# A change to a kernel

A Trainium2 kernel in raw Bass. Each change is traced through the code before it is run; then its result is given, and at the end why.

## The inputs

From the reference program:

~~~python
kernel_name = 'mk_conv_seq_d4_conv_nhwc512_r4_7338f1'
~~~

The reference program's inputs, by name, type and shape:

~~~text
x: float32 [8, 32, 32, 128]
L0_conv_gn_scale: float32 [128]
L0_conv_gn_bias: float32 [128]
L0_conv_w_qkv: float32 [128, 384]
L0_conv_w_out: float32 [128, 128]
L0_conv_b_out: float32 [128]
L1_conv_t: float32 [8]
L1_conv_gn_scale: float32 [128]
L1_conv_gn_bias: float32 [128]
L1_conv_w_qkv: float32 [128, 384]
L1_conv_b_qkv: float32 [384]
L1_conv_w_out: float32 [128, 128]
L1_conv_b_out: float32 [128]
L2_conv_ln_g: float32 [128]
L2_conv_ln_b: float32 [128]
L2_conv_Wq: float32 [128, 128]
L2_conv_bq: float32 [128]
L2_conv_Wk: float32 [128, 128]
L2_conv_bk: float32 [128]
L2_conv_Wv: float32 [128, 128]
L2_conv_bv: float32 [128]
L2_conv_Wp: float32 [128, 128]
L2_conv_bp: float32 [128]
L3_conv_gamma: float32 [128]
L3_conv_beta: float32 [128]
L3_conv_wq: float32 [128, 128]
L3_conv_bq: float32 [128]
L3_conv_wk: float32 [128, 128]
L3_conv_bk: float32 [128]
L3_conv_wv: float32 [128, 128]
L3_conv_bv: float32 [128]
L3_conv_wp: float32 [128, 128]
L3_conv_bp: float32 [128]
~~~

## The kernel

This version passes the check below. Parts that the changes do not touch are left out, as marked.

~~~python
from contextlib import ExitStack
import numpy as np
import concourse.bass as bass
from concourse import mybir
P = 128
IMAGES, TOKENS, CHANNELS = 8, 1024, 128
HEADS, HD = 8, 16
GROUP = 4
KT = TOKENS // P
HALF = TOKENS // 2
QT = KT // 2
LAYERS_WITH_HEADS = 2
HEAD_STAGES = [(0, 0), (0, 1)] + [s for i in range(IMAGES - 2) for s in ((1, i), (0, i + 2))] + [(1, 6), (1, 7)]
FULL_STAGES = [(2, 0), (2, 1)] + [s for i in range(IMAGES - 2) for s in ((3, i), (2, i + 2))] + [(3, 6), (3, 7)]
FULLS_AFTER = {4: 1, 6: 2, 8: 2, 10: 2, 12: 2, 14: 2, 15: 5}
ROUNDS_OF_STAGE = 4
STAGE_SLOTS = KT * ROUNDS_OF_STAGE
ROUNDS = ROUNDS_OF_STAGE * len(HEAD_STAGES)
SLOTS = KT * ROUNDS
TILES = GROUP * KT
PROB_RING = 3
WORK_BANKS = 3
SUMS = 8
HEAD_SCALE = float(HD) ** -0.5
FULL_SCALE = float(CHANNELS) ** -0.5
GN_EPS, LN_EPS = 1e-5, 1e-3
Q_PART = [0, 0, 1]
K_PART = [0, 1, 0]
PARTS = 2
PARTS_RING = 3
STACK = HD * len(Q_PART)
SHIFT = 2
SHIFTS = 2 * SHIFT
ROWS = P // 2
HEAD_PAIRS = HEADS // 2
F32, F32R = mybir.dt.float32, mybir.dt.float32r
ALU = mybir.AluOpType
ACT = mybir.ActivationFunctionType
AX_X = mybir.AxisListType.X
GN_STEPS, LN_STEPS = 8, 8
NO_BANK = ("stats", "apply", "lnstats0", "lnstats1", "lnapply0", "lnapply1")
SMALL = ("gn1", "gn2")
TAKEN_BY_ACT = ("in", "up", "back", "v")
PROJECTIONS = ("k0", "k1", "q0", "q1", "v0", "v1")
SPLIT = ("k0", "k1", "q0", "q1")
NORM = ("stats", "gn1", "gn2", "apply")
def half_of(name):
    return int(name[-1]) if name[-1] in "01" else 0
def kind_of(name):
    return name if name in ("gn1", "gn2") else name.rstrip("01")
class Plan:
    FIRST_TILES = 40
    def __init__(self):
        self.beats, self.head_beat, self.full_beat = [], {}, {}
        n = 0
        for g in range(len(HEAD_STAGES)):
            for s in range(STAGE_SLOTS):
                self.head_beat[g, s] = len(self.beats)
                self.beats.append(("head", STAGE_SLOTS * g + s))
            for _ in range(KT * FULLS_AFTER.get(g, 0)):
                self.full_beat[n] = len(self.beats)
                self.beats.append(("full", n))
                n += 1
        self.full_tiles = n
        self.full_index = {s: k for k, s in enumerate(FULL_STAGES)}
        self.head_index = {s: g for g, s in enumerate(HEAD_STAGES)}
        self.extra, self.available = {}, {}
        self.place_chunks()
        self.tiles = self.place_tiles()
        self.shifted = set()
        self.order = self.first()
        for b in range(len(self.beats)):
            self.order += self.beat(b)
        m = self.full_tiles // 2 - 1
        self.order += self.full_values(2 * m + 1) + [("y", m)]
        self.place_remainders()
        self.count()
    def in_pairs(self, item):
        return item[0] in ("pair", "scores", "turn") or item[0] == "chunk" and item[1] not in NO_BANK + SMALL
    def place_remainders(self):
        for n in reversed(range(len(self.order))):
            if self.order[n][0] != "chunk" or self.order[n][1] not in SPLIT:
                continue
            at, uses = n + 1, 0
            while at < len(self.order) and self.order[at][0] not in ("tile", "write"):
                uses += self.in_pairs(self.order[at])
                if uses == 2:
                    break
                at += 1
            else:
                at += at < len(self.order) and self.order[at][0] == "tile"
            self.order.insert(at, ("rest", *self.order[n][1:]))
    def put(self, beat, *items):
        self.extra.setdefault(beat, []).extend(items)
    def h(self, g, slot):
        return self.head_beat[g, 0] + slot
    def f(self, k, t):
        return self.full_beat[KT * k] + t
    def chain(self, beat, layer, image, names):
        for n in names:
            for m in n.split("+"):
                self.put(beat, ("chunk", m, layer, image))
            beat += 1
        return beat
    def project(self, beat, layer, image, names):
        end = self.chain(beat, layer, image, names)
        if layer < LAYERS_WITH_HEADS:
            g = self.head_index[layer, image]
            at = {}
            for n in names:
                for m in n.split("+"):
                    at[m] = beat
                beat += 1
            for c, n in enumerate(SPLIT):
                self.put(at[n] + 1, ("write", g, c))
                if c % 2:
                    self.put(at[n] + 2, ("read", g, n[0]))
            self.available[g] = at["q1"]
        return end
    def place_chunks(self):
        h, f, put = self.h, self.f, self.put
        one = list(PROJECTIONS)
        two = ["k0+k1+q0+q1", "v0+v1"]
        ln = ["up", "lnstats0", "lnstats1", "lnapply0", "lnapply1", "back"]
        ln_fast = ["up", "lnstats0+lnstats1", "lnapply0+lnapply1", "back"]
        last = IMAGES - 1
        for i in range(IMAGES):
            g0, g1 = self.head_index[0, i], self.head_index[1, i]
            k2, k3 = self.full_index[2, i], self.full_index[3, i]
            if i == 1:
                self.project(h(0, 1), 0, i, one)
            if i >= 2:
                at = h(g0 - 2, {2: 16, 3: 23, 4: 18}.get(i, 14))
                put(at - 3, ("load", i))
                at = self.chain(at, 0, i, ["in", "stats", "gn1", "gn2"])
                self.chain(at + (1 if i == 4 else 0), 0, i, ["apply"])
                self.project(h(g0 - 1, 1), 0, i, one)
            self.chain(h(g0, 28), 0, i, ["out0"])
            self.chain(h(g0 + 1, 4), 0, i, ["out1"])
            late = i in (0, last)
            self.chain(h(g0 + 1, 5 if i == 0 else 7), 1, i, NORM)
            if late:
                self.project(h(g1 - 1, 9 if i == 0 else 11), 1, i, one)
            elif g1 - 2 in FULLS_AFTER:
                self.project(h(g1 - 1, 0) - KT * FULLS_AFTER[g1 - 2] + 3, 1, i, ["k0", "k1", "q0", "q1", "v0+v1"])
            else:
                self.project(h(g1 - 1, 1), 1, i, one)
            self.chain(h(g1, 28), 1, i, ["out0"])
            if i == 0:
                self.chain(h(g1 + 1, 4), 1, i, ["out1"])
            else:
                put(h(g1, 31) + 1, ("chunk", "out1", 1, i))
            if i < 2:
                end = self.chain(h(2 * i + 3, 6 if i == 0 else 1), 2, i, ln)
                self.project(end + 1, 2, i, one)
            elif i < last:
                self.chain(f(k2 - 1, 1), 2, i, ln_fast)
                self.project(h(2 * i + 3, 1), 2, i, one)
            else:
                self.project(self.chain(f(k2 - 1, 1), 2, i, ln_fast), 2, i, two)
            up = ["up", *NORM]
            if i < last - 2:
                at = h(2 * i + 6, 1 if 2 * i + 6 == 14 else 13)
                self.project(self.chain(at, 3, i, up), 3, i, one)
            elif i == last - 2:
                self.project(self.chain(h(15, 13), 3, i, up), 3, i, one)
            else:
                self.project(self.chain(f(k3 - 1, 1), 3, i, ["up", "stats", "gn1+gn2", "apply"]), 3, i, two)
    def place_tiles(self):
        ready = [0] * len(HEAD_STAGES)
        for g, b in self.available.items():
            slots = self.STACK_SLOTS
            while slots > 0:
                slots -= 1 if self.beats[b][0] == "head" else 2
                b += 1
            ready[g] = b
        tiles = [(r, n) for r in range(ROUNDS) for n in range(TILES)]
        ends = len(self.beats)
        time, most, least = [0.0], [self.FIRST_TILES], [self.FIRST_TILES]
        for b, (kind, _) in enumerate(self.beats):
            time.append(time[-1] + (1.0 if kind == "head" else self.FULL_BEAT_WEIGHT))
            most.append(TILES * ROUNDS_OF_STAGE * sum(r <= b for r in ready))
            least.append(0)
        for r in range(1, ROUNDS):
            due, slots = self.head_beat[r // ROUNDS_OF_STAGE, KT * (r % ROUNDS_OF_STAGE)], self.DUE_BEFORE
            while slots > 0 and due > 0:
                due -= 1
                slots -= 1.0 if self.beats[due][0] == "head" else self.FULL_BEAT_WEIGHT
            for b in range(max(due, ready[r // ROUNDS_OF_STAGE] + 5), ends + 1):
                least[b] = max(least[b], TILES * (r + 1))
        least = [min(low, high) for low, high in zip(least, most)]
        done, at = [float(self.FIRST_TILES)], 0
        while at < ends:
            low, high, low_at, high_at, to = -1.0, 1e9, at, at, at
            while to < ends and low <= high:
                to += 1
                span = time[to] - time[at]
                if (least[to] - done[at]) / span >= low:
                    if (least[to] - done[at]) / span > high:
                        to, slope = high_at, high
                        break
                    low, low_at = (least[to] - done[at]) / span, to
                if (most[to] - done[at]) / span <= high:
                    if (most[to] - done[at]) / span < low:
                        to, slope = low_at, low
                        break
                    high, high_at = (most[to] - done[at]) / span, to
            else:
                to, slope = low_at, low
            done += [done[at] + slope * (time[b] - time[at]) for b in range(at + 1, to + 1)]
            at = to
        counts = [int(d + 1e-6) for d in done]
        at = {b: tiles[counts[b]:counts[b + 1]] for b in range(ends)}
        at[-1] = tiles[:self.FIRST_TILES]
        return at
    STACK_SLOTS = 11
    FULL_BEAT_WEIGHT = 1.6
    DUE_BEFORE = 5
    def first(self):
        order = [("load", 0), ("constants",), ("load", 1), ("merge",)]
        for i in range(2):
            order += [("chunk", n, 0, i) for n in ("in", *NORM)]
            if i == 0:
                for n in PROJECTIONS:
                    order.append(("chunk", n, 0, i))
                    if n in SPLIT:
                        order.append(("write", i, SPLIT.index(n)))
                    if n in ("k1", "q1"):
                        order.append(("read", i, n[0]))
                order.append(("biases",))
        return order + sum(self.tiles_of(-1), [])
    def tiles_of(self, b):
        groups = []
        for r, n in self.tiles.get(b, []):
            groups.append([("tile", r, n)])
            if n == 3 and r > 0 and ("shift", r - 1) not in self.shifted:
                groups[-1].append(("shift", r - 1))
                self.shifted.add(groups[-1][-1])
        for r, n in self.tiles.get(b - 1, [])[-1:]:
            if n == TILES - 1 and ("shift", r) not in self.shifted:
                groups[:1] = [(groups[0] if groups else []) + [("shift", r)]]
                self.shifted.add(("shift", r))
        return groups
    PATTERNS = {0: "PCPV", 1: "TPCPV", 2: "TPCTPV", 3: "TPCTPTV", 4: "TPCTTPTV"}
    def beat(self, b):
        kind, n = self.beats[b]
        groups, extra = self.tiles_of(b), list(self.extra.get(b, []))
        kinds = [self.beats[a][0] if 0 <= a < len(self.beats) else None for a in range(b - 2, b + 3)]
        def take(count):
            taken = sum(groups[:count], [])
            del groups[:count]
            return taken
        if kind == "head":
            r, s = n // KT, n % KT
            first, second = kinds[1] == "full", kinds[0] == "full" and kinds[1] == "head"
            own = not first and not second
            pairs = [("pair", 2 * n), ("pair", 2 * n + 1)] if own else []
            values = []
            if first:
                values.append(("y", self.beats[b - 1][1] // 2))
            elif n > 0:
                values.append(("values", n - 1))
                if s == 0:
                    values.append(("outputs", r - 1))
            if s == 3 and r % 4 in (3, 0) and r > 0 and not self.follows_full(n - 3):
                values.append(("back", r - 1))
            order = []
            for step in self.PATTERNS[min(4, len(groups))]:
                if step == "P" and pairs:
                    order.append(pairs.pop(0))
                elif step == "T" and groups:
                    order += groups.pop(0)
                elif step == "V":
                    order += values
                elif step == "C":
                    order += extra
            order += sum(groups, [])
            if kinds[3] == "full":
                m = self.beats[b + 1][1]
                order += [("scores", m), ("values", n), ("outputs", r), ("scores", m + 1)]
                groups = self.tiles_of(b + 1)
                order += take(len(groups) - 2) + [("back", r)] + take(2)
            return order
        if kinds[1] == "head":
            groups = []
        m = n // 2
        order = [("turn", n)]
        if n % 2 and kinds[0] == "full":
            order.append(("y", m - 1))
        order += take(2)
        if kinds[4] == "full":
            order.append(("scores", n + 2))
        elif "head" in kinds[3:]:
            u = self.beats[b + (1 if kinds[3] == "head" else 2)][1]
            order.append(("pair", 2 * u + (1 if kinds[3] == "head" else 0)))
        if kinds[1] == "full":
            order += self.full_values(n - 1)
        order += take(len(groups)) + extra
        if kinds[3] == "head":
            u = self.beats[b + 2][1]
            order += self.full_values(n)[:QT // 2] + [("pair", 2 * u)]
            order += self.full_values(n)[QT // 2:] + [("pair", 2 * u + 1)]
        return order
    def full_values(self, n):
        return [("pv", n // 2, QT * (n % 2) + k) for k in range(QT)]
    def follows_full(self, u):
        b = self.head_beat[u // STAGE_SLOTS, u % STAGE_SLOTS]
        return b > 0 and self.beats[b - 1][0] == "full"
    def count(self):
        self.bank, self.before, held, n = {}, {}, {}, 0
        self.use, self.takes, self.chunks = {}, {}, []
        self.gn, self.ln, self.roots, self.tile_nth = {}, {}, {}, {}
        self.pairs_before, pairs_held = {}, {}
        self.probs_before, probs_held = {}, {}
        self.outs_before, outs_held = {}, None
        self.tmp_before, tmp_held = {}, None
        ring = 0
        self.half, self.rows_first, self.upper = {}, {}, {}
        for item in self.order:
            kind = item[0]
            if kind == "tile":
                self.tile_nth[item] = len(self.tile_nth)
                rows = item[2] % 2
            if kind == "pair":
                self.rows_first[item] = 1 - rows
            if kind in ("tile", "shift") or kind == "chunk" and item[1] in SMALL:
                bank = n % WORK_BANKS
                n += 1
                self.bank[item], self.before[item] = bank, held.get(bank)
                held[bank] = item
            elif self.in_pairs(item):
                self.half[item] = ring % 2
                ring += 1
                self.pairs_before[item] = pairs_held.get(self.half[item])
                pairs_held[self.half[item]] = item
            if kind == "shift" or kind == "chunk" and item[1] not in NO_BANK:
                self.use[item] = len(self.use)
            if kind == "chunk" and item[1] in SPLIT:
                self.upper[item[1:]] = len(self.upper)
            elif kind in ("shift", "rest") or kind == "chunk" and item[1] not in NO_BANK:
                taken = ("chunk", *item[1:]) if kind == "rest" else item
                self.takes[taken] = sum(self.taker(c) == self.taker(item) for c in self.takes)
            if kind == "chunk" and item[1] == "stats":
                self.gn[item[2:]] = len(self.gn)
            if kind == "chunk" and item[1] == "lnstats0":
                self.ln[item[2:]] = len(self.ln)
            if kind == "chunk" and item[1] in ("gn2", "lnstats1"):
                self.roots[item[2:]] = len(self.roots)
        phase = []
        first = {}
        for b, (kind, n) in enumerate(self.beats):
            if kind == "head":
                phase.append(n)
                if b + 1 == len(self.beats) or self.beats[b + 1][0] == "full":
                    for u in phase:
                        first[u] = phase[0]
                    phase = []
        self.prob = {u: (u - first[u] + 2) % PROB_RING for u in first}
        for b, (kind, n) in enumerate(self.beats):
            if kind == "head":
                at = self.prob[n]
                self.probs_before["exp", n] = probs_held.get(at)
                probs_held[at] = ("values", n)
            else:
                if n % 2 == 0:
                    at = 2 - n // 2 % 2
                    self.probs_before["turn", n // 2] = probs_held.get(at)
                    probs_held[at] = ("pv", n // 2)
                if self.beats[b - 1][0] == "head":
                    start, before = n, probs_held.get(0)
                self.probs_before["f_exp", n] = before if n - start < 2 else ("turned", n - 2)
                probs_held[0] = ("turned", n)
        for item in self.order:
            if item[0] == "values" and item[1] % KT == 0:
                self.outs_before["values", item[1] // KT], outs_held = outs_held, ("outputs", item[1] // KT)
            if item[0] == "pv" and item[2] == 0:
                self.outs_before["pv", item[1]], outs_held = outs_held, ("y", item[1])
        for item in self.order:
# ... lines 379 to 387 left out
    def taker(self, item):
        return "act" if item[0] == "chunk" and kind_of(item[1]) in TAKEN_BY_ACT else "dve"
def attention_blocks(nc, x, weights, vectors, averages, out):
    plan = Plan()
    with ExitStack() as ctx:
        def sb(name, shape, dt=F32):
            return ctx.enter_context(nc.sbuf_tensor(name, shape, dt))
        def psum(name, shape, dt=F32):
            return ctx.enter_context(nc.psum_tensor(name, shape, dt))
        def sem(name):
            return ctx.enter_context(nc.semaphore(name))
# ... lines 399 to 412 left out
        k_full = sb("k_full", [P, 2, PARTS, TOKENS], F32R)
# ... lines 414 to 448 left out
        def w_of(layer, n):
            return w[:, (3 * layer + n) * P:(3 * layer + n + 1) * P]
        def w_out(layer, g=0):
            n = 12 + (2 * layer + g if layer < 2 else 2 + layer)
            return w[:, n * P:(n + 1) * P]
        def vec_of(layer, n):
            return vec[:, 5 * layer + n:5 * layer + n + 1]
        pairs = psum("pairs", [P, 2, 2, HALF])
        outs = psum("outs", [P, HALF])
        work = psum("work", [P, WORK_BANKS, HALF])
        scratch = {n: nc.dram_tensor(f"{n}_scratch", [len(Q_PART), HD, 2, HEADS, HALF], F32, kind="Internal").ap()
# ... lines 460 to 481 left out
        upper_ready = sem("upper_ready")
# ... lines 483 to 505 left out
        y_stored = [sem("y0_stored"), sem("y1_stored")]
        def taken(*chunk):
            item = chunk if chunk[0] == "shift" else ("chunk", *chunk)
            return taken_by[plan.taker(item)], plan.takes[item] + 1
        def bank_of(item):
            if item in plan.bank:
                return work[:, plan.bank[item], :]
            both = pairs[:, plan.half[item], :, :]
            return both[:, 0, :] if item[0] == "chunk" and item[1][-1] in "01" else both.rearrange("p a k -> p (a k)")
        def tiles_of(half):
            return slice(QT * half, QT * (half + 1))
        def columns_of(half):
            return slice(HALF * half, HALF * (half + 1))
        def heads_of(r):
            return GROUP // 2 * (r // 2 % 2), r % 2, r // ROUNDS_OF_STAGE % 2
        def h_of(layer, i):
            return h1[:, i % 2, :] if layer == 1 else h[:, :]
        def normed_of(layer, i):
            return tmp_columns if layer == 3 else x0[:, i % 2, :]
        def loaded_image(i):
            return y2[:, 1, :, :] if i == 1 else tmp[:, :, :]
        def image_at(tensor, i):
            return tensor[i].rearrange("(p j) c -> p j c", j=KT)
        def full_stage(n):
            return (n // KT, *FULL_STAGES[n // KT])
        def parts_of(name, layer, i):
            if layer < LAYERS_WITH_HEADS:
                both = parts[:, (4 * plan.head_index[layer, i] + SPLIT.index(name)) % PARTS_RING, :, :]
            else:
                to = q_full if name[0] == "q" else k_full
                both = to[:, plan.full_index[layer, i] % 2, :, columns_of(half_of(name))]
            return both[:, 0, :], both[:, 1, :]
        def bias_of(name, layer):
            return qbias[:, layer:layer + 1] if name[0] == "q" else vec_of(layer, 3)
        def y_done(layer, i, pairs_of_tiles):
            return f_y, QT * plan.full_index[layer, i] + pairs_of_tiles
        def tmp_free(use):
            before = plan.tmp_before[use]
            if before is None:
                return None
            if before[0] == "load":
                return taken("in", 0, before[1])
            if before[0] == "ln":
                return taken("back", 2, before[1])
            return h_ready, plan.gn[3, before[1]] + 1
        with nc.Block() as block:
            @block.sync
            def _(sp):
                def load(i):
                    if i >= 2:
                        sp.wait_ge(*tmp_free(("load", i)))
                    sp.dma_start(loaded_image(i), image_at(x, i)).then_inc(image_loaded[i % 2], 16)
                def write(g, c):
                    n, half, at = SPLIT[c][0], half_of(SPLIT[c]), (4 * g + c) % PARTS_RING
                    sp.wait_ge(*taken(SPLIT[c], *HEAD_STAGES[g]))
                    if g > 0:
                        sp.wait_ge(stacked[n], 32 * g)
                    for b, part in enumerate(K_PART if n == "k" else Q_PART):
                        to = scratch[n][b, :, half, :, :].rearrange("r h t -> h r t")
                        sp.dma_start(to, parts[:, at, part, :].bitcast(F32)).then_inc(parts_out[at], 16)
                def read(g, n):
                    to, first = (ks, 0) if n == "k" else (qs, 2)
                    if g == 0:
                        sp.wait_ge(ones_ready if n == "k" else zeros_ready, 2)
                    if g >= 2:
                        sp.wait_ge(pair_full, 2 * STAGE_SLOTS * (g - 1))
                    for c in range(4 * g + first, 4 * g + first + 2):
                        sp.wait_ge(parts_out[c % PARTS_RING], 48 * (c // PARTS_RING + 1))
                    for half in range(2):
                        rows = to[ROWS * half:ROWS * half + STACK, g % 2, :, :, :].rearrange("r a m t -> r (a m) t")
                        heads = scratch[n].rearrange("b r a (m h) t -> h (b r) (a m) t", h=2)
                        sp.dma_start(rows.bitcast(F32), heads[half]).then_inc(stacked[n], 16)
                def shift(r):
                    first, a, i = heads_of(r)
                    sp.wait_ge(*taken("shift", r))
                    for half in range(2):
                        for j in range(SHIFT):
                            at = ROWS * (half + 1) - SHIFT + j
                            row = qs[at:at + 1, i, a, first:first + GROUP // 2, :]
                            part = shift_parts[TILES // 4 * half:TILES // 4 * (half + 1), j, :]
                            sp.dma_start(row.rearrange("o h (n q) -> o (h n) q", n=QT).bitcast(F32),
                                         part.bitcast(F32)).then_inc(shift_in[r % 2], 16)
                def store(m):
                    k, layer, i = full_stage(2 * m)
                    final = k + 1 == len(FULL_STAGES)
                    if layer != 3 or m % 2 == 0 and not final:
                        return
                    tiles = slice(2 * (m % QT) - (0 if final else 2), 2 * (m % QT) + 2)
                    sp.wait_ge(f_y, m + 1)
                    sp.dma_start(image_at(out, i)[:, tiles, :], y2[:, i % 2, tiles, :]
                                 ).then_inc(y_stored[i % 2], 16)
# ... lines 597 to 623 left out
            def _(pool):
                def inverse_root(layer, i):
                    n = KT if layer == 2 else 1
                    if layer == 2:
                        pool.wait_ge(ln_step, LN_STEPS * plan.ln[layer, i] + 6)
                    else:
                        pool.wait_ge(*taken("gn2", layer, i))
                    nc.gpsimd.tensor_tensor(rstd[:, 0:n], var_eps[:, 0:n], minus_half[:, 0:n],
                                            ALU.pow).then_inc(rstd_ready, 1)
                def scale_outputs(r):
                    g, half = r // 2 % 2, r % 2
                    pool.wait_ge(o_inverse, r + 1)
                    if r >= ROUNDS_OF_STAGE:
                        pool.wait_ge(o_ready, 2 * (r // ROUNDS_OF_STAGE - 1) + half + 1)
                    inv = o_inv[:, :].unsqueeze(2).to_broadcast([P, HALF // 32, HD])
                    nc.gpsimd.tensor_tensor(o_both[:, half, :, HD * g:HD * (g + 1)], o_turn[:, :, 0:HD], inv,
                                            ALU.mult).then_inc(o_scaled, 1)
                def add_bias(layer, i):
                    if layer == 2:
                        pool.wait_ge(ln_step, LN_STEPS * (plan.ln[layer, i] + 1))
                        to = x2tok[:, :, :]
                    else:
                        pool.wait_ge(*taken("up", 3, i))
                        to = y2[:, i % 2, :, :]
                    if plan.full_index[layer, i] == 0:
                        pool.wait_ge(biases_ready, 1)
                    bias = obias_row[:, layer - 2, :].unsqueeze(1).to_broadcast([P, KT, CHANNELS])
                    nc.gpsimd.tensor_tensor(to, to, bias, ALU.add).then_inc(skip_ready, 1)
# ... lines 652 to 667 left out
            def _(act):
                def chunk(item):
# ... lines 670 to 707 left out
                    last.then_inc(taken_by["act"], 1)
                def shift(r):
                    act.wait_ge(bank_full, plan.use["shift", r] + 1)
                    if r > 0:
                        act.wait_ge(shift_in[(r - 1) % 2], 16 * SHIFTS * ((r + 1) // 2))
                    nc.scalar.copy(shift_parts[:, 0, :], bank_of(("shift", r))[0:TILES // 2, 0:P]
                                   ).then_inc(shift_hi, 1)
                def probs_free(use):
                    before = plan.probs_before[use]
                    if before is None:
                        return
                    kind, n = before
                    if kind == "values":
                        act.wait_ge(pv_done, n + 1)
                    elif kind == "turned":
                        act.wait_ge(f_turned, n + 1)
                    elif kind == "pv":
                        act.wait_ge(f_pv, n + 1)
                def exp(t):
                    u, n = t // 2, t % 2
                    if n == 0:
                        probs_free(("exp", u))
                    act.wait_ge(pair_full, t + 1)
                    nc.scalar.activation(probs[:, plan.prob[u], 2 * n:2 * n + 2, :],
                                         pairs[:, plan.half["pair", t], :, :], ACT.Exp,
                                         scale=HEAD_SCALE).then_inc(exp_done, 1)
                def full_exp(n):
                    act.wait_ge(f_max, n + 1)
                    probs_free(("f_exp", n))
                    nc.scalar.activation(p_full[:, n % 2, :], bank_of(("scores", n)), ACT.Exp,
                                         bias=neg_max1[:, n % SUMS:n % SUMS + 1],
                                         accum_out=sum1[:, n % SUMS:n % SUMS + 1]).then_inc(f_exp, 1)
                def full_copy(n):
                    act.wait_ge(f_turned, n + 1)
                    m = n // 2
                    if n % 2 == 0:
                        probs_free(("turn", m))
                    nc.scalar.copy(pT_full[m % 2][:, :, P * (n % 2):P * (n % 2 + 1)],
                                   bank_of(("turn", n)).rearrange("p (k q) -> p k q", q=P)).then_inc(f_copied, 1)
                act.wait_ge(qbias_ready, 4)
                for item in plan.order:
# ... lines 749 to 760 left out
            def _(dve):
                def chunk(item):
# ... lines 763 to 768 left out
                    if kind == "stats":
                        dve.wait_ge(*taken({0: "in", 1: "out1", 3: "up"}[layer], 0 if layer == 1 else layer, i))
                        for t in range(2):
                            nc.vector.bn_stats(stats[:, t, :], normed_of(layer, i)[:, columns_of(t)]
# ... lines 773 to 775 left out
                    elif kind == "gn1":
                        dve.wait_ge(bank_full, plan.use[item] + 1)
                        nc.vector.tensor_copy(gmean[:, :], bank_of(item)[:, 0:1]).then_inc(taken_by["dve"], 1)
                        dve.wait_ge(*taken(name, layer, i))
                        nc.vector.tensor_tensor(dev[:, :], mv[:, 0, 0:1], gmean[:, :], ALU.subtract
                                                ).then_inc(gn_step, 1)
# ... lines 782 to 800 left out
                    elif kind == "lnstats":
                        if half == 0:
                            dve.wait_ge(*taken("up", layer, i))
                        for j in range(QT * half, QT * (half + 1)):
                            last = nc.vector.bn_stats(stats[:, j, :], x2tok[:, j, :])
# ... lines 806 to 822 left out
                    elif kind == "out":
# ... lines 824 to 827 left out
                        nc.vector.scalar_tensor_tensor(x_of[:, i % 2, columns_of(half)], bank_of(item),
                                                       obias[:, layer:layer + 1], x_of[:, i % 2, columns_of(half)],
                                                       ALU.add, ALU.add).then_inc(taken_by["dve"], 1)
                def rest(name, layer, i):
                    upper, to = parts_of(name, layer, i)
                    dve.wait_ge(upper_ready, plan.upper[name, layer, i] + 1)
                    nc.vector.scalar_tensor_tensor(to, bank_of(("chunk", name, layer, i)), bias_of(name, layer),
                                                   upper.bitcast(F32), ALU.add, ALU.subtract
                                                   ).then_inc(taken_by["dve"], 1)
                def shift(r):
                    dve.wait_ge(shift_hi, r + 1)
                    nc.vector.tensor_tensor(shift_parts[:, 1, :], bank_of(("shift", r))[0:TILES // 2, 0:P],
                                            shift_parts[:, 0, :].bitcast(F32), ALU.subtract
                                            ).then_inc(taken_by["dve"], 1)
                def tile_maximum(r, n):
                    t = plan.tile_nth["tile", r, n]
                    dve.wait_ge(tile_full, t + 1)
                    column = TILES // 2 * (n % 2) + n // 2
                    nc.vector.tensor_reduce(part_max[:, r % 2, column:column + 1], bank_of(("tile", r, n)),
                                            AX_X, ALU.max, negate=True).then_inc(tile_max, 1)
                    if n == TILES - 1:
                        dve.wait_ge(tile_max, t + 1)
                        nc.vector.tensor_reduce(neg_max[:, r % 2, :],
                                                part_max[:, r % 2, :].rearrange("p (n a) -> p n a", a=2),
                                                AX_X, ALU.min).then_inc(max_ready, 1)
                def turn_outputs(r):
                    dve.wait_ge(pv_done, KT * (r + 1))
                    if r > 0:
                        dve.wait_ge(o_scaled, r)
                    nc.vector.transpose(o_turn[:, :, :].rearrange("p b c -> p (b c)"), outs[:, :]
                                        ).then_inc(o_turned, 1)
                    dve.wait_ge(o_turned, r + 1)
                    nc.vector.reciprocal(o_inv[:, :], o_turn[:, :, HD]).then_inc(o_inverse, 1)
                def turn_back(r):
                    dve.wait_ge(o_scaled, r + 1)
                    if r > ROUNDS_OF_STAGE:
                        last_out = ("out1", *HEAD_STAGES[r // ROUNDS_OF_STAGE - 1])
                        if r % 2:
                            last_out = ("out0", *HEAD_STAGES[r // ROUNDS_OF_STAGE])
                        dve.wait_ge(bank_full, plan.use["chunk", *last_out] + 1)
                    elif r % 2:
                        dve.wait_ge(bank_full, plan.use["chunk", "out0", *HEAD_STAGES[0]] + 1)
                    nc.vector.transpose(oT[:, :],
                                        o_both[:, r % 2, :, :].rearrange("p b c -> p (b c)")).then_inc(o_ready, 1)
                def full_max(n):
                    dve.wait_ge(f_scores, n + 1)
                    nc.vector.tensor_reduce(neg_max1[:, n % SUMS:n % SUMS + 1],
                                            bank_of(("scores", n)), AX_X, ALU.max, negate=True).then_inc(f_max, 1)
                def full_inverse(n):
                    dve.wait_ge(f_exp, n + 1)
                    nc.vector.reciprocal(inv1[:, n % SUMS:n % SUMS + 1], sum1[:, n % SUMS:n % SUMS + 1]
                                         ).then_inc(f_inv, 1)
# ... lines 880 to 895 left out
                def zeros(half):
                    first = ROWS * half + ROWS // 2
                    nc.vector.memset(q_stack[first:first + ROWS // 2, :].bitcast(F32), 0.0).then_inc(zeros_ready, 1)
# ... lines 899 to 905 left out
                for item in plan.order:
# ... lines 907 to 909 left out
                    elif kind == "biases":
# ... lines 911 to 914 left out
                        for layer in (2, 3):
                            nc.vector.tensor_scalar(w_of(layer, 0), w_of(layer, 0), FULL_SCALE, None, ALU.mult
                                                    ).then_inc(scaled_ready, 1)
                        for n, column in enumerate((22, 23, 14, 19)):
                            nc.vector.tensor_copy(bias_columns[:, n, :],
                                                  vec[:, column:column + 1].to_broadcast([P, P])
# ... lines 921 to 930 left out
                        nc.vector.tensor_copy(w_of(3, 2), outs[:, 2 * P:3 * P]).then_inc(products_kept, 1)
                    elif kind == "tile":
                        tile_maximum(*item[1:])
                    elif kind == "rest":
                        rest(*item[1:])
                    elif kind == "shift":
                        shift(item[1])
                    elif kind == "outputs":
                        turn_outputs(item[1])
                    elif kind == "back":
                        turn_back(item[1])
                    elif kind == "scores":
                        full_max(item[1])
                    elif kind == "turn":
                        full_inverse(item[1])
                    elif kind == "y":
                        full_output(item[1])
            @block.tensor
            def _(pe):
                def wait_for_bank(item):
                    before = plan.before[item]
                    if before is None:
                        return
                    if before[0] == "tile":
                        pe.wait_ge(tile_max, plan.tile_nth[before] + 1)
                    elif before[0] == "shift":
                        pe.wait_ge(*taken(*before))
                    else:
                        pe.wait_ge(*taken(*before[1:]))
                def turn(bank, blocks, source):
                    for n, j in enumerate(blocks):
                        last = nc.tensor.transpose(bank[:, P * n:P * (n + 1)], source(j), ident)
                    return last
                def chunk(item):
                    _, name, layer, i = item
                    if name in NO_BANK:
                        return
                    kind, half = kind_of(name), half_of(name)
                    bank = bank_of(item)
                    if name in SMALL:
                        wait_for_bank(item)
                    else:
                        wait_for_pairs(item)
                    if kind == "in":
                        pe.wait_ge(image_loaded[i % 2], 16 * (i // 2 + 1))
                        last = turn(bank, range(KT), lambda j: loaded_image(i)[:, j, :])
                    elif kind == "up" and layer == 2:
                        pe.wait_ge(*taken("out1", 1, i))
                        last = turn(bank, range(KT), lambda j: h1[:, i % 2, P * j:P * (j + 1)])
                    elif kind == "up":
                        pe.wait_ge(*y_done(2, i, QT))
                        last = turn(bank, range(KT), lambda j: y2[:, i % 2, j, :])
                    elif kind == "back":
                        pe.wait_ge(ln_step, LN_STEPS * (plan.ln[layer, i] + 1))
                        last = turn(bank, range(KT), lambda j: tmp[:, j, :])
                    elif kind == "gn1":
                        pe.wait_ge(gn_step, GN_STEPS * plan.gn[layer, i] + 3)
                        last = nc.tensor.matmul(bank[:, 0:1], group_avg[layer], mv[:, 0, 0:1],
                                                start=True, stop=True)
                    elif kind == "gn2":
                        pe.wait_ge(gn_step, GN_STEPS * plan.gn[layer, i] + 5)
                        last = nc.tensor.matmul(bank[:, 0:1], group_avg[layer], var_in[:, :],
                                                start=True, stop=True)
                    elif kind in ("q", "k", "v"):
                        if layer == 2:
                            pe.wait_ge(*taken("back", 2, i))
                        else:
                            pe.wait_ge(h_ready, plan.gn[layer, i] + 1)
                        if (layer, i) == (0, 0):
                            pe.wait_ge(weights_loaded, 16)
                        if kind == "v":
                            if (layer, i) == (2, 0):
                                pe.wait_ge(products_kept, 2)
                            for j in range(QT):
                                t = QT * half + j
                                last = nc.tensor.matmul(bank[:, P * j:P * (j + 1)],
                                                        h_of(layer, i)[:, P * t:P * (t + 1)], w_of(layer, 2),
                                                        start=True, stop=True)
                        else:
                            if (name, layer, i) == ("q0", 2, 0):
                                pe.wait_ge(scaled_ready, 2)
                            last = nc.tensor.matmul(bank, w_of(layer, "qk".index(kind)),
                                                    h_of(layer, i)[:, columns_of(half)], start=True, stop=True)
                    elif kind == "out":
                        pe.wait_ge(weights_merged, 16 * GROUP)
                        pe.wait_ge(o_ready, 2 * plan.head_index[layer, i] + half + 1)
                        last = nc.tensor.matmul(bank, w_out(layer), oT[:, :], start=True, stop=True)
                    last.then_inc(bank_full, 1)
                def shift(r):
                    wait_for_bank(("shift", r))
                    pe.wait_ge(max_ready, r + 1)
                    nc.tensor.transpose(bank_of(("shift", r))[0:TILES // 2, 0:P], neg_max[:, r % 2, :], ident
                                        ).then_inc(bank_full, 1)
                def score_tile(r, n):
                    first, a, i = heads_of(r)
                    heads, t, keys, half = first + n // (2 * KT), n // 4 % QT, n // 2 % 2, n % 2
                    rows = slice(ROWS * half, ROWS * (half + 1) - SHIFT)
                    if n == 0 and r % ROUNDS_OF_STAGE == 0:
                        for name in "kq":
                            pe.wait_ge(stacked[name], 32 * (r // ROUNDS_OF_STAGE + 1))
                    wait_for_bank(("tile", r, n))
                    nc.tensor.matmul(bank_of(("tile", r, n)), qs[rows, i, a, heads, P * t:P * (t + 1)],
                                     ks[rows, i, keys, heads, :], start=True, stop=True).then_inc(tile_full, 1)
                def wait_for_pairs(item):
                    before = plan.pairs_before[item]
                    if before is None:
                        return
                    if before[0] == "pair":
                        pe.wait_ge(exp_done, before[1] + 1)
                    elif before[0] == "scores":
                        pe.wait_ge(f_exp, before[1] + 1)
                    elif before[0] == "turn":
                        pe.wait_ge(f_copied, before[1] + 1)
                    else:
                        pe.wait_ge(*taken(*before[1:]))
                def pair(t):
                    u, n = t // 2, t % 2
                    r, key = u // KT, u % KT
                    first, a, i = heads_of(r)
                    if key == 0 and n == 0:
                        pe.wait_ge(shift_in[r % 2], 16 * SHIFTS * (r // 2 + 1))
                    wait_for_pairs(("pair", t))
                    start = plan.rows_first["pair", t]
                    for half in (start, 1 - start):
                        rows = slice(ROWS * half, ROWS * (half + 1))
                        last = nc.tensor.matmul(pairs[:, plan.half["pair", t], half, :],
                                                ks[rows, i, key // QT, first + n, P * (key % QT):P * (key % QT + 1)],
                                                qs[rows, i, a, first + n, :], start=True, stop=True)
                    last.then_inc(pair_full, 1)
                def wait_for_outs(before):
                    if before is None:
                        return
                    if before[0] == "outputs":
                        pe.wait_ge(o_turned, before[1] + 1)
                    else:
                        pe.wait_ge(f_y, before[1] + 1)
                def values(u):
                    r, key = u // KT, u % KT
                    first, a, i = heads_of(r)
                    pe.wait_ge(exp_done, 2 * (u + 1))
                    if key == 0:
                        before = plan.outs_before["values", r]
                        if r == 0:
                            pe.wait_ge(products_kept, 2)
                        wait_for_outs(before)
                    for n in range(GROUP):
                        at = (HD + 1) * (2 * first + n)
                        last = nc.tensor.matmul(outs[2 * HD * n:2 * HD * (n + 1), :],
                                                v_heads[:, i, key, at:at + 2 * HD],
                                                probs[:, plan.prob[u], n, :],
                                                start=key == 0, stop=key == KT - 1)
                    last.then_inc(pv_done, 1)
                def full_scores(n):
                    k, layer, i = full_stage(n)
                    if n % KT == 0:
                        pe.wait_ge(*taken("q1", layer, i))
                    wait_for_pairs(("scores", n))
                    queries = slice(P * (n % KT), P * (n % KT + 1))
                    products = list(zip(Q_PART, K_PART))
                    for q, key in products:
                        for half in range(2):
                            last = nc.tensor.matmul(pairs[:, plan.half["scores", n], half, :],
                                                    q_full[:, k % 2, q, queries], k_full[:, k % 2, key, columns_of(half)],
                                                    start=(q, key) == products[0], stop=(q, key) == products[-1])
                    last.then_inc(f_scores, 1)
                def full_turn(n):
                    pe.wait_ge(f_exp, n + 1)
                    wait_for_pairs(("turn", n))
                    turn(bank_of(("turn", n)), range(KT), lambda j: p_full[:, n % 2, P * j:P * (j + 1)]
                         ).then_inc(f_turned, 1)
                def full_values(m, step):
                    at, layer, i = full_stage(2 * m)
                    j = step // QT
                    if step == 0:
                        pe.wait_ge(*taken("v1", layer, i))
                        wait_for_outs(plan.outs_before["pv", m])
                    if step % QT == 0:
                        pe.wait_ge(f_copied, 2 * m + j + 1)
                    for k in range(2 * (step % QT), 2 * (step % QT) + 2):
                        last = nc.tensor.matmul(outs[:, P * j:P * (j + 1)], pT_full[m % 2][:, k, P * j:P * (j + 1)],
                                                v_full[:, at % 2, k, :], start=k == 0, stop=k == KT - 1)
                    if step == KT - 1:
                        last.then_inc(f_pv, 1)
                def biases():
# ... lines 1115 to 1132 left out
                for item in plan.order:
# ... lines 1134 to 1136 left out
                    elif kind == "biases":
                        biases()
                    elif kind == "tile":
                        score_tile(*item[1:])
                    elif kind == "shift":
                        shift(item[1])
                    elif kind == "pair":
                        pair(item[1])
                    elif kind == "values":
                        values(item[1])
                    elif kind == "scores":
                        full_scores(item[1])
                    elif kind == "turn":
                        full_turn(item[1])
                    elif kind == "pv":
                        full_values(*item[1:])
def kernel(**inputs):
# ... lines 1154 to 1158 left out
    C = CHANNELS
    def by_kind(w):
        return w.reshape(w.shape[0], HEADS, 3, HD).transpose(0, 2, 1, 3).reshape(w.shape[0], 3 * C)
    def padded(w):
        n = w.shape[1]
        rows = np.zeros((HEADS, 2 * HD, n), w.dtype)
        rows[:, :HD] = w.reshape(HEADS, HD, n)
        return rows.reshape(2, P, n).transpose(1, 0, 2).reshape(P, 2 * n)
# ... lines 1167 to 1174 left out
    vectors = np.stack([
# ... lines 1176 to 1180 left out
        axis=1)
    block8 = np.kron(np.eye(C // 8), np.full((8, 8), 1 / 8)).astype(np.float32)
    block4 = np.kron(np.eye(C // 4), np.full((4, 4), 1 / 4)).astype(np.float32)
    averages = np.concatenate([block8, block4,
                               np.eye(C, dtype=np.float32)], axis=1)
# ... lines 1186 to 1189 left out
    args = [nc.dram_tensor(n, v.shape, _mybir.dt.from_np(v.dtype), kind="ExternalInput").ap()
            for n, v in arrays.items()]
    out = nc.dram_tensor("out", (IMAGES, TOKENS, C), _mybir.dt.float32, kind="ExternalOutput").ap()
# ... lines 1193 to 1196 left out
~~~

## The check

Each version is built for the chip and then run in the instruction-level simulator with its race detector on. The run must end, and the outputs must be finite and agree with the reference within bounds. A version can fail by a data race, a semaphore race, a deadlock, NaN or inf, wrong values, a read of memory that it has not written, or a refusal by the build. The simulator fills memory that was never written with NaN and refuses most reads of bytes that still belong to an earlier tile.

## Change 1, to the kernel above

~~~diff
--- before.py
+++ after.py
@@ -43,6 +43,7 @@
 TAKEN_BY_ACT = ("in", "up", "back", "v")
 PROJECTIONS = ("k0", "k1", "q0", "q1", "v0", "v1")
 SPLIT = ("k0", "k1", "q0", "q1")
+HALVES = PROJECTIONS + ("out0", "out1")
 NORM = ("stats", "gn1", "gn2", "apply")
 def half_of(name):
     return int(name[-1]) if name[-1] in "01" else 0
@@ -68,6 +69,8 @@
         self.place_chunks()
         self.tiles = self.place_tiles()
         self.shifted = set()
+        self.narrow = {c for b, (kind, _) in enumerate(self.beats) if kind == "full"
+                       for c in self.extra.get(b, []) if c[0] == "chunk" and c[1] in HALVES}
         self.order = self.first()
         for b in range(len(self.beats)):
             self.order += self.beat(b)
@@ -76,20 +79,26 @@
         self.place_remainders()
         self.count()
     def in_pairs(self, item):
-        return item[0] in ("pair", "scores", "turn") or item[0] == "chunk" and item[1] not in NO_BANK + SMALL
+        return (item[0] in ("pair", "scores", "turn") or
+                item[0] == "chunk" and item[1] not in NO_BANK + SMALL and item not in self.narrow)
+    def in_work(self, item):
+        return (item[0] in ("tile", "shift") or item[0] == "chunk" and item[1] not in NO_BANK and
+                not self.in_pairs(item))
     def place_remainders(self):
         for n in reversed(range(len(self.order))):
-            if self.order[n][0] != "chunk" or self.order[n][1] not in SPLIT:
+            item = self.order[n]
+            if item[0] != "chunk" or item[1] not in SPLIT:
                 continue
-            at, uses = n + 1, 0
-            while at < len(self.order) and self.order[at][0] not in ("tile", "write"):
-                uses += self.in_pairs(self.order[at])
-                if uses == 2:
+            at, pairs, works = n + 1, 0, 0
+            while at < len(self.order) and self.order[at][0] not in ("tile", "write", "values"):
+                pairs += self.in_pairs(self.order[at])
+                works += self.in_work(self.order[at])
+                if pairs == 2 or works == WORK_BANKS:
                     break
                 at += 1
             else:
                 at += at < len(self.order) and self.order[at][0] == "tile"
-            self.order.insert(at, ("rest", *self.order[n][1:]))
+            self.order.insert(at, ("rest", *item[1:]))
     def put(self, beat, *items):
         self.extra.setdefault(beat, []).extend(items)
     def h(self, g, slot):
@@ -154,13 +163,13 @@
                 end = self.chain(h(2 * i + 3, 6 if i == 0 else 1), 2, i, ln)
                 self.project(end + 1, 2, i, one)
             elif i < last:
-                self.chain(f(k2 - 1, 1), 2, i, ln_fast)
-                self.project(h(2 * i + 3, 1), 2, i, one)
+                end = self.chain(f(k2 - 1, 1), 2, i, ln_fast)
+                self.project(end, 2, i, ["k0+k1", "q0+q1", "v0+v1"])
             else:
                 self.project(self.chain(f(k2 - 1, 1), 2, i, ln_fast), 2, i, two)
             up = ["up", *NORM]
             if i < last - 2:
-                at = h(2 * i + 6, 1 if 2 * i + 6 == 14 else 13)
+                at = h(6, 13) if i == 0 else h(2 * i + 5, 1)
                 self.project(self.chain(at, 3, i, up), 3, i, one)
             elif i == last - 2:
                 self.project(self.chain(h(15, 13), 3, i, up), 3, i, one)
@@ -242,6 +251,7 @@
                 self.shifted.add(("shift", r))
         return groups
     PATTERNS = {0: "PCPV", 1: "TPCPV", 2: "TPCTPV", 3: "TPCTPTV", 4: "TPCTTPTV"}
+    CHUNK_PATTERNS = {0: "PCPV", 1: "TPCPV", 2: "TPCTPV", 3: "TPCTPTV", 4: "TPCTTPTV"}
     def beat(self, b):
         kind, n = self.beats[b]
         groups, extra = self.tiles_of(b), list(self.extra.get(b, []))
@@ -265,7 +275,8 @@
             if s == 3 and r % 4 in (3, 0) and r > 0 and not self.follows_full(n - 3):
                 values.append(("back", r - 1))
             order = []
-            for step in self.PATTERNS[min(4, len(groups))]:
+            chunk = any(c[0] == "chunk" and c[1] not in NO_BANK for c in extra)
+            for step in (self.CHUNK_PATTERNS if chunk else self.PATTERNS)[min(4, len(groups))]:
                 if step == "P" and pairs:
                     order.append(pairs.pop(0))
                 elif step == "T" and groups:
@@ -323,7 +334,7 @@
                 rows = item[2] % 2
             if kind == "pair":
                 self.rows_first[item] = 1 - rows
-            if kind in ("tile", "shift") or kind == "chunk" and item[1] in SMALL:
+            if self.in_work(item):
                 bank = n % WORK_BANKS
                 n += 1
                 self.bank[item], self.before[item] = bank, held.get(bank)
@@ -967,7 +978,7 @@
                         return
                     kind, half = kind_of(name), half_of(name)
                     bank = bank_of(item)
-                    if name in SMALL:
+                    if item in plan.bank:
                         wait_for_bank(item)
                     else:
                         wait_for_pairs(item)
~~~

### Trace

1. The hunks in order.
 - `HALVES` names the eight half-width chunks.
 - `self.narrow` collects the `HALVES` chunks placed in full beats.
 - `in_pairs` drops narrow items and `in_work` adds them, so they move from PSUM `pairs` to the three `work` banks.
 - `place_remainders` counts `pairs == 2` or `works == WORK_BANKS`, and also stops at "values".
 - `place_chunks` moves layer 2 images 2..6 into full beats 5..7, and layer 3 images 1..4 to `h(2i+5, 1)`.
 - `CHUNK_PATTERNS` is added, with the same contents as `PATTERNS`.
 - `count` assigns a bank through `in_work`.
 - The PE chunk calls `wait_for_bank` when `item in plan.bank`.

2. `CHUNK_PATTERNS`. Both dictionaries hold identical strings, so the beat order does not change through this hunk.

3. Shapes in a work bank. `bank_of` returns `work[:, bank, :]`, 512 fp32, which is 2 KiB. A v half writes 4×128 columns; q, k and out halves write 512. `pairs` gave `both[:, 0, :]`, also 512. Each matmul stays in one bank, which the Trainium skill's PSUM page requires.

4. Release of a work bank. Could a reuse pass too early? `wait_for_bank` sends a chunk in `before` to `taken(*before[1:])`. For a split chunk `plan.takes` is counted at its "rest", the last reader, and `rest` itself waits on `upper_ready`. Reuse is therefore ordered after both readers.

5. Deadlock over work banks. Could a rest land behind a tile that needs its bank? That takes two work items between the chunk and the first tile. For k0+k1 in a full beat, k1 is one; the next beat gives `turn` and then the tile, which is the second use, not the third. A lone shift comes before `scores` or `pair`, where pairs reaches 2 and the loop breaks. Four chunks in one beat occur only for image 7, in the final burst after head stage 15, where no tiles remain. No cycle appears here.

6. Layer 3 moved. Image 1 goes to `h(7,1)`: up, stats, gn1, gn2, apply in slots 1..5 and projections in 6..11. Its input needs f_y ≥ 4·1+4 = 8; full stage 1 ends in the burst after head 6, so it is available. `tmp` is next loaded for image 5 at h(7,11), and `tmp_before` is derived from the order. `h` is rewritten by layer 0 apply at h(7,18), after v1 at 11. The last moved case, image 4 at h(13,1), needs stage 7, which ran after head 12. These close.

7. Layer 2 moved. Image 2 has k2 = 3, so back is at f(2,4), k0+k1 at f(2,5), q0+q1 at f(2,6) and v0+v1 at f(2,7). Slot 3%2 = 1 was last read by stage 1, whose scores and pv stand earlier in PE order. The Trainium skill's TensorE page says matmuls complete in program order, so `bank_full` covers those reads before ACT writes. Image 6 at f(10,5..7) is alike with slot 1 and stage 9.

8. Order of the rests. `full_scores` waits only for `taken("q1", layer, i)` when `n % KT == 0`. Does that still cover the remainders of k0, k1 and q0? It does only if q1's rest is the last of the four on VectorE. Take image 7, layer 2: k2 = 13, ln_fast at f(12,1..4), then `two`, so "k0+k1+q0+q1" is all in f(12,5). All four are in `narrow` now.

9. The order around it, with no tiles:
 - f(12,5) ends with k0, k1, q0, q1 as extras.
 - f(12,6) has even n, so no "y"; it gives `("turn", n)`, then `("scores", n + 2)`, which is the first score tile of stage 13.

 `place_remainders` walks backwards.
 - q1: turn makes pairs 1 and scores makes 2; the break inserts rest q1 just before scores.
 - q0: q1 is works 1, turn is pairs 1, rest q1 counts for nothing, scores makes pairs 2. `insert(at, …)` puts rest q0 just before scores, so after rest q1.
 - k1: q0 and q1 make works 2, then turn, both rests, scores. Rest k1 goes after rest q0.
 - k0: k1, q0, q1 make works 3; rest k0 goes before q1.

 The result is k0, k1, q0, rest k0, q1, turn, rest q1, rest q0, rest k1, scores(stage 13, tile 0).

10. The same item in the earlier code, as a check. All four counted as pairs uses: k0's rest came before q0, k1's before q1, q0's before turn, q1's before scores. Rest q1 was last, so the wait on q1 covered all. The change reverses this.

11. Semaphore values. Let rest k0 take the DVE count to T. Rest q1 then takes it to T+1, rest q0 to T+2 and rest k1 to T+3 (nothing else taken by DVE lies between). `plan.takes` is counted from this order, so PE waits for T+1. Rest q0 still writes `q_full[:, 1, 1, 0:512]`, and rest k1 writes `k_full[:, 1, 1, 512:1024]`.

12. Does another wait cover them? Scores also calls `wait_for_pairs`: two pairs uses earlier is scores of f(12,7), so the wait is on `f_exp`. That score's maximum precedes these rests on VectorE. The preceding turn waits on `f_exp` and on an earlier pairs holder, none of them tied to these rests. The ACT side of `upper_ready` orders only upper parts. Nothing printed orders PE behind T+2 or T+3.

13. What PE reads. `products` are (0,0), (0,1), (1,0). Key part 1 of columns 512:1024 is read by the second product; query part 1 of tile 0, columns 0:128, by the third. Those are the bytes of rests k1 and q0. Step 9's order repeats for layer 3 image 7 at f(14,5), read by stage 15.

14. The smaller groups. For q0+q1 with a tile following, both inserts land at tile+1, giving q0 before q1, and scores come later, so these are less exposed.

15. Unseen lines of chunk and full_output do not add a wait to `full_scores`, which is printed whole. The forecast is a data race on `q_full` and `k_full` between VectorE remainders and PE scores of stage 13. It is unordered on every schedule; wrong values would be only a possible consequence. No deadlock or build refusal was found ahead of it.

Verdict before the run: it fails with a data race (chance of passing: 5 in 100).

### Result

The version failed with a data race.

~~~text
RaceCondition: Single-core race (core 0)
READ(k_full) without proper synchronization with prior op WRITE(k_full) which is DVE instruction #3245, but this READ is only synchronized with DVE instructions through #3243.
Prior Instruction I-11658 : DVE TensorScalarPtr wait:S[upper_ready]>=118 out=[dt.float32r@k_full_set+3584:[[4096, 128], [1, 512]]] in=[dt.float32@work_set+512:[[1536, 128], [1, 512]], dt.float32@vec_set+13:[[24, 128], [1, 1]], dt.float32@k_full_set+2560:[[4096, 128], [1, 512]]] op0=AluOpType.add reverse0=False op1=AluOpType.subtract reverse1=False apply_transpose=False is_tensor_scalar_addr=False is_scalar_tensor_tensor=True is_tensor_tensor_scan=False negate_second_output=False  update:S[taken_by_dve]++1
Current Instruction I-26030 :  PE Matmult out=[dt.float32@pairs_set+512:[[2048, 128], [1, 512]]] in=[dt.float32r@k_full_set+3584:[[4096, 128], [1, 512]], dt.float32r@q_full_set+2048:[[4096, 128], [1, 128]]] start_tensor_calc=False stop_tensor_calc=False tile_size=(128, 128) tile_position=(0, 0) 
~~~

## Trying a fix

Steps 8 to 13 found it: DVE #3245 is rest k1, waiting for `upper_ready` 118 and writing slot 1 at `k_full_set+3584`; the PE Matmult I-26030 reads there, synchronized only through #3243, rest q1. `full_scores` must await all four remainders, whatever their order.

~~~diff
--- before.py
+++ after.py
@@ -1095,5 +1095,6 @@
                     k, layer, i = full_stage(n)
                     if n % KT == 0:
-                        pe.wait_ge(*taken("q1", layer, i))
+                        for name in SPLIT:
+                            pe.wait_ge(*taken(name, layer, i))
                     wait_for_pairs(("scores", n))
                     queries = slice(P * (n % KT), P * (n % KT + 1))
~~~

The four waits reach T+3, so the first score tile follows every remainder, also in stages 14 and 15, which use the same four-chunk group. Each remainder stands before those scores in VectorE order and needs only earlier matmuls and the upper parts, so no cycle appears. The work-bank reuse already waits per chunk. The risk left is another fault of the moved chunks, in left-out lines, which the first race hid. Chance of passing: 84 in 100.

The patched version passed the check.

The pass confirms that waiting for every remainder closes the race; the patched version was not run on a chip. The patch cures the fault and keeps the change whole. It adds three further waits before the first score tile of each full stage. The shown code has no second place to mend: `write` waits for each split chunk by itself. The moved chunks passed only together, so no single hunk is proven.

## Why change 1 failed

The rule comes from the code: a wait on a counting semaphore covers only the increments up to its value, so a single wait must name the last remainder. In the first kernel all four chunks counted as pairs uses, so rest q1 came last. A run on a chip could be harmed (not run): the Trainium skill's architecture page says engines synchronize only through semaphores, so PE could read stale key remainders.

The trace in hindsight. Steps 8 to 11 decided it, and their order of the remainders holds.

One step is false. Step 5: "Four chunks in one beat occur only for image 7". Layer 3, image 6 also takes the last branch with `two`, at f(13,5). That beat lies in the final burst too, so the deadlock finding stands.

Step 13 names layer 3 image 7 as a repeat; image 6 of layer 3, read by stage 14, repeats it as well. The result settles step 12's doubt: no other wait covered k1. Step 13's `q_full` race was not reported; in the patched version `full_scores` waits for q0's remainder by name.

To carry over. When a change alters where deferred writes are inserted, check that a consumer waiting on one count of a shared semaphore still waits on the last of them, especially where insertion runs in reverse and several items stop at the same place.
